# A change to a kernel

A Trainium2 kernel in raw Bass. Each change is traced through the code before it is run; then its result is given, and at the end why.

## The inputs

The reference program's inputs, by name, type and shape:

~~~text
L0_attn_x: float32 [1, 2048, 128]
L0_attn_w: float32 [128]
L0_attn_u: float32 [128]
L0_attn_rk: float32 [128]
L0_attn_rv: float32 [128]
L0_attn_rr: float32 [128]
L0_attn_crk: float32 [128]
L0_attn_crr: float32 [128]
L0_attn_Wk: float32 [128, 128]
L0_attn_Wv: float32 [128, 128]
L0_attn_Wr: float32 [128, 128]
L0_attn_Wck: float32 [512, 128]
L0_attn_Wcv: float32 [128, 512]
L0_attn_Wcr: float32 [128, 128]
L0_attn_ln1_g: float32 [128]
L0_attn_ln1_b: float32 [128]
L0_attn_ln2_g: float32 [128]
L0_attn_ln2_b: float32 [128]
L0_ffn_Wqkv: float32 [6, 128, 3072]
L0_ffn_q_scale: float32 [6, 64]
L0_ffn_k_scale: float32 [6, 64]
L0_ffn_Wo: float32 [6, 1024, 128]
L0_ffn_ln_g: float32 [6, 128]
L0_ffn_ln_b: float32 [6, 128]
L0_ffn_W1: float32 [6, 128, 682]
L0_ffn_b1: float32 [6, 682]
L0_ffn_W2: float32 [6, 341, 128]
L0_ffn_b2: float32 [6, 128]
L1_attn_Wk: float32 [32, 128]
L1_attn_Wv: float32 [32, 128]
L1_attn_Wq: float32 [32, 128]
L1_attn_Wo: float32 [128, 32]
L1_attn_ckw: float32 [32, 4]
L1_attn_ckb: float32 [32]
L1_attn_cvw: float32 [32, 4]
L1_attn_cvb: float32 [32]
L1_attn_cqw: float32 [32, 4]
L1_attn_cqb: float32 [32]
L1_attn_mW1: float32 [32, 32]
L1_attn_mW2: float32 [32, 32]
L1_attn_aW: float32 [32, 128]
L1_attn_ab: float32 [32]
L1_attn_eW: float32 [32, 128]
L1_attn_eb: float32 [32]
L1_attn_tW: float32 [32, 128]
L1_attn_tb: float32 [32]
L1_attn_norm_g: float32 [128]
L1_attn_gW: float32 [128, 128]
L1_attn_gb: float32 [128]
L1_ffn_W1: float32 [128, 512]
L1_ffn_b1: float32 [512]
L1_ffn_A1: float32 [3, 128, 8]
L1_ffn_B1: float32 [3, 8, 512]
L1_ffn_R1: float32 [128, 3]
L1_ffn_W2: float32 [512, 128]
L1_ffn_b2: float32 [128]
L1_ffn_A2: float32 [3, 512, 8]
L1_ffn_B2: float32 [3, 8, 128]
L1_ffn_R2: float32 [512, 3]
L2_attn_w_qkv: float32 [128, 3072]
L2_attn_w_out: float32 [1024, 128]
L2_attn_b_out: float32 [128]
L2_ffn_fast_b: float32 [16, 16]
L2_ffn_w_fc: float32 [512, 128]
L2_ffn_w_proj: float32 [128, 512]
L2_ffn_u: float32 [512, 16]
L2_ffn_v: float32 [16, 128]
L2_ffn_gate: float32 []
L3_attn_qkv_w: float32 [384, 128]
L3_attn_qkv_b: float32 [384]
L3_attn_out_w: float32 [128, 128]
L3_attn_out_b: float32 [128]
L3_attn_decay_alpha: float32 [16]
L3_ffn_W1: float32 [512, 128]
L3_ffn_b1: float32 [512]
L3_ffn_W2: float32 [128, 512]
L3_ffn_b2: float32 [128]
~~~

## The kernel

This version passes the check below. Parts that the changes do not touch are left out, as marked.

~~~python
from contextlib import ExitStack
import numpy as np
import concourse.bass as bass
from concourse import mybir
ALU = mybir.AluOpType
ACT = mybir.ActivationFunctionType
AX = mybir.AxisListType
F32 = mybir.dt.float32
BF16 = mybir.dt.bfloat16
P = 128
T = 2048
CH = 512
NCH = T // CH
NB = T // P
# ... lines 15 to 18 left out
class Steps:
    def __init__(self, eng, sem):
        self.eng, self.sem, self.n = eng, sem, 0
    def __call__(self, ins):
        self.n += 1
        ins.then_inc(self.sem, 1)
        self.eng.wait_ge(self.sem, self.n)
# ... lines 26 to 39 left out
def program(nc, d, out, stages=(0, 1, 2, 3), branches="af"):
    with ExitStack() as ctx:
# ... lines 42 to 46 left out
        def S(name):
            if "_in" in name and name not in whole:
                whole[name] = ctx.enter_context(nc.semaphore(name))
            if name in whole:
                return whole[name]
            mine = named.setdefault(scope["branch"], {})
            if name not in mine:
                mine[name] = SHARED[len(mine)]
            return mine[name]
        def sb(name, shape, dt=F32):
            return ctx.enter_context(nc.sbuf_tensor(name, shape, dt))
        PS = ctx.enter_context(nc.psum_tensor("banks", [P, 8, CH], F32))
        xT = sb("xT", [P, T])
        xn = sb("xn", [P, T])
# ... lines 61 to 65 left out
        def v(name):
            return vec[:, VI[name]:VI[name] + 1]
        def ck(buf, c, n=CH):
            return buf[:, c * n:(c + 1) * n]
# ... lines 70 to 81 left out
        def store_act(act):
            for c in range(NCH):
                act.wait_ge(S("y_turned"), c + 1)
                nc.scalar.activation(xtok[:, 4 * c:4 * c + 4].rearrange("p a b -> p (a b)"), PS[:, c], ACT.Copy).then_inc(S("y_ready"), 1)
# ... lines 86 to 110 left out
        def ln_dve(n, src, xc, std, dst, bank=0, it=0, g=None, b=None):
            dve = nc.vector
            for c in range(NCH):
                dve.wait_ge(S(n + "_mean"), it * NCH + (c + 1))
                nc.vector.tensor_tensor(ck(xc, c), ck(src, c), PS[:, bank + c], ALU.subtract).then_inc(S(n + "_xc"), 1)
            for c in range(NCH):
                dve.wait_ge(S(n + "_rstd"), it * NCH + (c + 1))
                if g is None:
                    nc.vector.tensor_tensor(ck(dst, c), ck(xc, c), ck(std, c), ALU.mult).then_inc(S(n + "_out"), 1)
                else:
                    nc.vector.tensor_tensor(ck(xc, c), ck(xc, c), ck(std, c), ALU.mult).then_inc(S(n + "_xhat"), 1)
                    dve.wait_ge(S(n + "_xhat"), it * NCH + (c + 1))
                    nc.vector.tensor_scalar(ck(dst, c), ck(xc, c), g, b, ALU.mult, ALU.add).then_inc(S(n + "_out"), 1)
        def branch_end(eng, k):
            eng.drain().then_inc(S("branch_end"), 1)
            eng.wait_ge(S("branch_end"), 5 * k)
            if eng is nc.gpsimd:
                eng.sem_clear(range(SHARED[0].num, SHARED[-1].num + 1)).then_inc(S("cleared"), 1)
            eng.wait_ge(S("cleared"), k)
            eng.drain()
# ... lines 131 to 213 left out
        def lf_loads_sp(sp):
            first = bass.ds(0, 1)
# ... lines 216 to 298 left out
        def rw_pe(pe):
# ... lines 300 to 304 left out
            def centre0(c):
                pe.wait_ge(S("rw_made"), 1)
                pe.wait_ge(S("xT_ready"), c + 1)
                nc.tensor.matmul(PS[:, 4 + c], rw_iavg, ck(xT, c), start=True, stop=True).then_inc(S("ln0_xc"), 1)
# ... lines 309 to 440 left out
        def rw_act(act):
            def tables(name):
                nc.scalar.preload_act_table_set(name)
            def load(c):
                act.wait_ge(S("x_turned"), c + 1)
                nc.scalar.activation(ck(xT, c), PS[:, c], ACT.Copy).then_inc(S("xT_ready"), 1)
# ... lines 447 to 595 left out
        def rw_dve(dve):
            st = Steps(dve, S("rw_step"))
            def xhat1(c):
                dve.wait_ge(S("ln0_rstd"), c + 1)
                nc.vector.tensor_tensor(ck(xn, c), PS[:, 4 + c], ck(z_std, c), ALU.mult).then_inc(S("ln0_out"), 1)
                dve.wait_ge(S("rw_rstd1"), c + 1)
                dve.wait_ge(S("ln0_out"), c + 1)
                nc.vector.tensor_tensor(sh(rw_cur, c), ck(xn, c), ck(z_sq, c), ALU.mult).then_inc(S("rw_xh1"), 1)
# ... lines 604 to 617 left out
            def gap(c):
                if c >= 2:
                    dve.wait_ge(S("rw_share"), c - 1)
                nc.vector.tensor_tensor(rw_gap[:, c % 2], ck(rw_M, c), PS[:, BK], ALU.subtract).then_inc(S("rw_gap"), 1)
            def newer(c):
                nc.vector.tensor_tensor(rw_e2[:, c % 2], PS[:, BK], sh(rw_M, c), ALU.subtract).then_inc(S("rw_newer"), 1)
            def older(c):
                nc.vector.tensor_tensor(rw_e1[:, c % 2], ck(rw_M, c), sh(rw_M, c), ALU.subtract).then_inc(S("rw_older"), 1)
# ... lines 626 to 654 left out
            def x1(c):
                nc.vector.tensor_tensor(ck(rw_x1, c), rw_y[:, c % 2], ck(xn, c), ALU.add).then_inc(S("rw_x1"), 1)
# ... lines 657 to 681 left out
            def done(c):
                dve.wait_ge(S("rw_rv"), c + 1)
                nc.vector.tensor_tensor(ck(xT, c), ck(xT, c), rw_out[:, c % 2], ALU.add).then_inc(S("x_attn0"), 1)
# ... lines 685 to 690 left out
            nc.vector.tensor_tensor(rw_iavg, ident, avg, ALU.subtract).then_inc(S("rw_made"), 1)
# ... lines 692 to 694 left out
            nc.vector.tensor_tensor(rw_wr[:, 1], ck(rw_w, 2, P), rw_wr[:, 0], ALU.subtract).then_inc(S("rw_made"), 1)
# ... lines 696 to 803 left out
        def lf_pe(pe):
# ... lines 805 to 849 left out
            def scores(n, l, end, half):
                if half == 0:
# ... lines 852 to 859 left out
                    pe.sem_inc(S("lf_masking"), 1)
# ... lines 861 to 962 left out
        def lf_act(act):
            def block_in(n, l):
# ... lines 965 to 969 left out
                nc.scalar.activation(lf_xb[0:DH, n % 4], lf_y[0:DH, 1 + t * P:1 + (t + 1) * P], ACT.Copy).then_inc(S("lf_xb"), 1)
                nc.scalar.activation(lf_xb[DH:P, n % 4], lf_y[DH:P, t * P:(t + 1) * P], ACT.Copy).then_inc(S("lf_xb"), 1)
# ... lines 972 to 986 left out
            def keep_q(n, l):
                if n >= 2:
                    act.wait_ge(S("lf_s"), l * NB + (n - 1))
                for j in range(2):
                    act.wait_ge(S("lf_tq"), l * 2 * NB + (2 * n + j + 1))
                    nc.scalar.activation(lf_qT[n % 2][:, 4 * j:4 * j + 4].rearrange("p a b -> p (a b)"), PS[:, 6 + j], ACT.Copy, scale=8.0).then_inc(S("lf_qT"), 1)
            def keep_k(n, l):
# ... lines 994 to 996 left out
                nc.scalar.activation(lf_kT[(n + 1) % 2][:, :, 0:WIN], k[:, :, P - WIN:P], ACT.Copy, scale=lf_one[:, 0:1]).then_inc(S("lf_kT"), 1)
            def keep_v(n, l):
# ... lines 999 to 1005 left out
                nc.scalar.activation(lf_V[n % 4], PS[:, 6:8].rearrange("p a b -> p (a b)"), ACT.Copy).then_inc(S("lf_v"), 1)
# ... lines 1007 to 1010 left out
            def keep_o(n, l):
# ... lines 1012 to 1014 left out
                nc.scalar.activation(lf_OT[n % 2].rearrange("p a (w q) -> p w a q", q=2 * WIN), PS[:, 0:2].rearrange("p w (a q) -> p w a q", q=2 * WIN),
                                     ACT.Copy).then_inc(S("lf_ot"), 1)
            def shifted(c, l):
# ... lines 1018 to 1021 left out
                nc.scalar.activation(lf_xc[0:DH], ck(lf_y2[:, 1:T + 1], f)[0:DH], ACT.Copy).then_inc(S("lf_xs"), 1)
                nc.scalar.activation(lf_xc[DH:P], ck(lf_y2, f)[DH:P], ACT.Copy).then_inc(S("lf_xs"), 1)
# ... lines 1024 to 1080 left out
        def lf_dve(dve):
            st = Steps(dve, S("lf_step"))
            st(nc.vector.memset(lf_y[:, 0:1], 0.0))
            for c in range(NCH):
                nc.vector.tensor_copy(ck(lf_y[:, 1:T + 1], c), ck(xn, c)).then_inc(S("lf_y"), 1)
# ... lines 1086 to 1118 left out
            def soft(n, l):
# ... lines 1120 to 1123 left out
                nc.vector.tensor_tensor(lf_E, s, lf_st[:, 0].unsqueeze(2).broadcast_to([P, HEADS, 2 * WIN]), ALU.subtract).then_inc(S("lf_sub"), 1)
# ... lines 1125 to 1142 left out
            def centre(c, l):
                dve.wait_ge(S("lf_mean"), l * NCH + (c + 1))
                nc.vector.tensor_tensor(lf_xc, lf_xc, PS[:, 6], ALU.subtract).then_inc(S("lf_xc"), 1)
# ... lines 1146 to 1193 left out
            for c in range(NCH):
                dve.wait_ge(S("lf_y"), DEPTH * NCH + c + 1)
                nc.vector.tensor_tensor(ck(xT, c), ck(xT, c), ck(lf_y[:, 1:T + 1], c), ALU.add).then_inc(S("x_ffn0"), 1)
# ... lines 1197 to 1282 left out
        def tf_pe(L):
            def f(pe):
# ... lines 1285 to 1292 left out
                for c in range(NCH):
                    for m in range(HT):
# ... lines 1295 to 1297 left out
                        nc.tensor.matmul(PS[:, m], tf_inT[:, m], ck(xn, c), start=True, stop=True).then_inc(S(n + "hmm"), 1)
# ... lines 1299 to 1307 left out
        def tf_fast_act(act):
            act.wait_ge(S("tf2_fv"), 1)
            nc.scalar.activation(tf_fv[0:16], PS[0:16, 0, 0:P], ACT.Copy).then_inc(S("tf2_fv_kept"), 1)
            act.wait_ge(S("tf2_uv"), 1)
            nc.scalar.activation(tf_uv.rearrange("p a b -> p (a b)"), PS[:, 1], ACT.Copy, scale=tf_gate).then_inc(S("tf2_uv_kept"), 1)
        def tf_turned_act(act, L):
            for j, t in enumerate((tf_inT, tf_outT)):
                act.wait_ge(S(f"tf{L}_turned"), j + 1)
                nc.scalar.activation(t.rearrange("p a b -> p (a b)"), PS[:, 2 + j], ACT.Copy).then_inc(S(f"tf{L}_wT"), 1)
# ... lines 1317 to 1331 left out
        def tf_early_dve(dve, L):
# ... lines 1333 to 1361 left out
            nc.vector.scalar_tensor_tensor(out=tf_tern[:, 1], in0=tf_out, scalar=tf_half[:, HT:HT + 1], in1=tf_abs[:, 1], op0=ALU.is_gt, op1=ALU.subtract).then_inc(S(n + "tern"), 1)
        def tf_dve(L, aside=None):
            def f(dve):
                n = f"tf{L}_"
                def add(c):
                    dve.wait_ge(S(n + "o"), c + 1)
                    a, op = (tf_scale[:, HT:HT + 1], ALU.mult) if L == 2 else (v("l3b2"), ALU.add)
                    nc.vector.scalar_tensor_tensor(out=ck(xT, c), in0=PS[:, 4 + c % 2], scalar=a, in1=ck(xT, c), op0=op, op1=ALU.add).then_inc(S(n + "x"), 1)
# ... lines 1370 to 1455 left out
        def at_pe(pe):
# ... lines 1457 to 1468 left out
            def turn(l, i):
# ... lines 1470 to 1474 left out
                for h in range(2):
                    if b == 0:
                        pe.wait_ge(S("at_exp"), l * 64 + (2 * (2 * c + x) + h + 1))
                        pe.sem_inc(S("at_turning"), 1)
                    elif h == 0:
                        pe.sem_inc(S("at_turning"), 1)
# ... lines 1481 to 1583 left out
        def at_act(act):
# ... lines 1585 to 1591 left out
            def turned(l, i):
# ... lines 1593 to 1596 left out
                nc.scalar.activation(at_PT[x][:, :, 4 * b:4 * b + n, t % 2 * P + at_D:(t % 2 + 1) * P],
                                     PS[:, 5, 0:n * P].rearrange("p (h a b) -> p h a b", h=2, b=at_D), ACT.Copy).then_inc(S("at_ptB"), 1)
            def inverse(l, q):
# ... lines 1600 to 1602 left out
                nc.scalar.activation(at_R, PS[:, 7], ACT.Copy).then_inc(S("at_rk"), 1)
            def made(l, c, i):
                take(at_made(c, i), l * 24 + (12 * (c // 8 + 1) + at_made(c, i) + 1), (c // 8 + 1) % 2)
            def take(u, n, p, bank=7):
# ... lines 1607 to 1610 left out
                if j == 0:
                    nc.scalar.activation(ck(at_q[p], g), PS[:, bank], ACT.Copy, scale=at_w[:, 3 * P:3 * P + 1]).then_inc(S("at_q"), 1)
                else:
                    nc.scalar.activation(at_V[p][:, 4 * g:4 * g + 4].rearrange("p a b -> p (a b)"), PS[:, bank], ACT.Copy).then_inc(S("at_v"), 1)
# ... lines 1615 to 1716 left out
        def at_pool(pool):
            def widen(l, q):
# ... lines 1719 to 1721 left out
                pool.sem_inc(S("at_widening"), 1)
# ... lines 1723 to 1730 left out
        MD, MC = 32, 64
# ... lines 1732 to 1785 left out
        s0, rest, end = slice(0, 1), slice(1, MC), slice(MC - 1, MC)
# ... lines 1787 to 1812 left out
        def tt_pe(pe):
            def projected(c):
                pe.wait_ge(S("ln1_out"), c + 1)
                nc.tensor.matmul(PS[:, c], tt_w[:, 0:P], ck(xn, c), start=True, stop=True).then_inc(S("tt_kvq"), 1)
                nc.tensor.matmul(PS[0:96, 4 + c], tt_w[:, P:P + 96], ck(xn, c), start=True, stop=True).then_inc(S("tt_gates"), 1)
# ... lines 1818 to 1822 left out
            def tokens(c, bank, first, last):
# ... lines 1824 to 1831 left out
                m.then_inc(S("tt_turned"), last - first)
# ... lines 1833 to 1837 left out
            def key_query(c, bank, first, last):
# ... lines 1839 to 1843 left out
                m.then_inc(S("tt_kq"), last - first)
# ... lines 1845 to 1853 left out
            def gates(c):
                pe.wait_ge(S("tt_oln"), c + 1)
                nc.tensor.matmul(PS[:, c], tt_gw, ck(xn, c), start=True, stop=True).then_inc(S("tt_og"), 1)
# ... lines 1857 to 2033 left out
        def tt_act(act):
            gb = tt_cw[0:96, 5:6]
            def inputs(c):
                act.wait_ge(S("tt_kvq"), c + 1)
                nc.scalar.activation(ck(tt_xp[:, 3:T + 3], c), PS[:, c], ACT.Copy).then_inc(S("tt_xp"), 1)
# ... lines 2039 to 2052 left out
            def keep_a(c, bank):
                nc.scalar.activation(part(tt_X, top, c)[:, :, s0], of_bank(top, bank)[:, :, s0], ACT.Identity, scale=-1.0, bias=1.0)
                nc.scalar.activation(part(tt_a, tok, c)[:, :, rest], of_bank(tok, bank)[:, :, rest], ACT.Identity, scale=-1.0, bias=1.0)
                nc.scalar.activation(part(tt_a, key, c)[:, :, rest], of_bank(tok, bank)[:, :, rest], ACT.Identity, scale=-1.0, bias=1.0).then_inc(S("tt_aa"), 1)
            def queries(c):
                act.wait_ge(S("tt_conv"), c + 1)
                nc.scalar.activation(ck(tt_q0, c)[lo], ck(tt_c, c)[hi], ACT.Copy).then_inc(S("tt_q0"), 1)
            def keep_tokens(c, bank):
# ... lines 2061 to 2065 left out
                nc.scalar.activation(tt_vt[tok, of(c)], z[:, :, 0:32], ACT.Copy).then_inc(S("tt_vt"), 1)
            def rows_ab(c):
                act.wait_ge(S("tt_scan"), 2 * c + 2)
                nc.scalar.activation(tt_RR[key, of(c)], part(tt_Y, tok, c), ACT.Copy).then_inc(S("tt_rows"), 1)
            def experts_turned(c):
                act.wait_ge(S("mo_tz"), c + 1)
                o = slice(64 * (c % 2), 64 * (c % 2) + 32)
                nc.scalar.activation(mo_zT0[o, c // 2], PS[o, 4 + c // 2], ACT.Copy).then_inc(S("mo_zT"), 1)
# ... lines 2074 to 2119 left out
            def keep(c):
# ... lines 2121 to 2123 left out
                nc.scalar.activation(mo_zp[:, c % 2], PS[:, c % 2], ACT.Copy).then_inc(S("mo_zp"), 1)
# ... lines 2125 to 2127 left out
            def turned(c):
# ... lines 2129 to 2132 left out
                nc.scalar.activation(mo_zT[o], PS[o, 1], ACT.Copy).then_inc(S("mo_zT"), 1)
            def outs(c):
                act.wait_ge(S("tt_o"), c + 1)
                nc.scalar.activation(ck(tt_osq, c), PS[:, c], ACT.Square).then_inc(S("tt_osq"), 1)
                nc.scalar.activation(ck(tt_o, c), PS[:, c], ACT.Copy, scale=v("norm_g")).then_inc(S("tt_okept"), 1)
# ... lines 2138 to 2142 left out
            def grad(n, p, ret):
# ... lines 2144 to 2149 left out
                nc.scalar.activation(tt_dpf[lo], PS[lo, 1, 0:MC], ACT.Copy).then_inc(S("tt_dpf"), 1)
# ... lines 2151 to 2160 left out
                nc.scalar.activation(tt_T[1 - p][key, 32:96], PS[key, 2, 0:64], ACT.Copy).then_inc(S("tt_w2"), 1)
            def ret(n, p, j):
# ... lines 2163 to 2165 left out
                else:
                    act.wait_ge(S("tt_rout"), n + 1)
                    nc.scalar.activation(one(tt_ret, lo, n), PS[lo, 3, 128:192], ACT.Copy).then_inc(S("tt_ret"), 1)
# ... lines 2169 to 2194 left out
        def tt_dve(dve):
# ... lines 2196 to 2199 left out
            def logits(z, g, st_, k):
# ... lines 2201 to 2203 left out
                nc.vector.tensor_tensor(g, z[:, :, ER:EZ], st_[:, 0].unsqueeze(2).broadcast_to([P, st_.shape[2], EX]), ALU.subtract).then_inc(S("mo_sub"), 1)
# ... lines 2205 to 2227 left out
            def added(c, bank):
                dve.wait_ge(S("mo_out"), c + 1)
                nc.vector.scalar_tensor_tensor(out=ck(xT, c), in0=PS[:, bank], scalar=v("l1b2"), in1=ck(xT, c), op0=ALU.add, op1=ALU.add).then_inc(S("x_ffn1"), 1)
# ... lines 2231 to 2238 left out
            def scaled(c):
# ... lines 2240 to 2242 left out
                nc.vector.tensor_tensor(ck(xT, c), ck(xT, c), ck(tt_o, c), ALU.add).then_inc(S("x_attn1"), 1)
# ... lines 2244 to 2341 left out
            def grad(n, p, ret):
# ... lines 2343 to 2352 left out
                nc.vector.scalar_tensor_tensor(out=tt_A[tok], in0=tt_tanh[tok], scalar=1.0, in1=z[tok, 64:96], op0=ALU.subtract, op1=ALU.mult).then_inc(S("tt_A"), 1)
                dve.wait_ge(S("tt_A"), n + 1)
                nc.vector.tensor_tensor(tt_B[tok], tt_tanh[tok], tt_A[tok], ALU.subtract).then_inc(S("tt_B"), 1)
                dve.wait_ge(S("tt_pt"), n + 1)
                nc.vector.tensor_tensor(z[tok, 32:64], PS[tok, 1, 0:32], tt_vt[tok, n], ALU.subtract).then_inc(S("tt_dpt"), 1)
# ... lines 2358 to 2426 left out
        bi_H, bi_D, bi_G = 16, 8, NCH
        bi_R = bi_H // 2 * bi_G
        bi_QP, bi_KP = (0, 0, 0, 1, 1, 2), (0, 1, 2, 0, 1, 0)
        bi_v = [arena.f32(2 * NB * 32).rearrange("p (h t f) -> p h t f", h=2, t=NB) for _ in range(2)]
        bi_PT = [arena.f32(2 * CH) for _ in range(4)]
        bi_part = [arena.bf16(T) for _ in range(6)]
        bi_va = arena.f32(bi_H * NB * 32).rearrange("p (h t f) -> p h t f", h=bi_H, t=NB)
# ... lines 2434 to 2446 left out
        bi_q, bi_kl, bi_kr = ([bi_feat[:, (2 * x + p) * T // 2:(2 * x + p + 1) * T // 2].bitcast(BF16) for p in range(2)] for x in range(3))
        bi_wqk = arena.f32(2 * P)
        bi_bqk = arena.f32(2)
        bi_wv = arena.f32(bi_H * 32)
        bi_woT = arena.f32(P)
        bi_bv = arena.f32(1)
        bi_bo = arena.f32(1)
        bi_wo = [arena.f32(P) for _ in range(2)]
# ... lines 2455 to 2466 left out
        bi_q32, bi_k32 = z_xc, z_sq
        bi_own = slice(32, 38)
        bi_seq = [(x, n) for n in range(16) for x in ("SL" if n != 13 else "SLM")]
        bi_LEAD = 5
        def bi_rounds(eng, first, rnd, last):
            first()
            rnd(0, 0, 0, 2, False)
            with eng.Fori(0, bi_R // 8 - 1) as i:
# ... lines 2475 to 2478 left out
            last(bi_R)
# ... lines 2480 to 2495 left out
        bi_fq = nc.dram_tensor("features_q", (54, bi_H, T), BF16, kind="Internal").ap()
        bi_fk = nc.dram_tensor("features_k", (48, bi_H, T), BF16, kind="Internal").ap()
        bi_fj = nc.dram_tensor("features_j", (2, 3, 2 * bi_H, T), BF16, kind="Internal").ap()
        def bi_feature(sp, dst, src):
            sp.dma_start(dst, src).then_inc(S("bi_feat_in"), 16)
        def bi_early_sp(sp):
            for n, t in (("alpha", bi_alpha), ("row", bi_row), ("off", bi_offs), ("tri", bi_tri), ("wqk", bi_wqk), ("bqk", bi_bqk), ("wv", bi_wv), ("woT", bi_woT), ("bv", bi_bv)):
                sp.dma_start(t, d["at3_" + n]).then_inc(S("bi_const_in"), 16)
            for m in range(3):
                sp.wait_ge(S("bi_jparts"), m + 1)
                t = bi_part[6 + m]
                for s in range(2):
                    bi_feature(sp, bi_fj[s, m], t[32 * s:32 * s + 32])
                    bi_feature(sp, bi_fq[32 + 3 * s + m], t[64 + 16 * s:80 + 16 * s])
                if m == 0:
                    sp.wait_ge(S("bi_zeroed"), 1)
                    for p in range(2):
                        for o in (0, 64):
                            bi_feature(sp, bi_q[p][o + 54:o + 60], t[96:102])
                            bi_feature(sp, bi_kl[p][o + 32:o + 38], t[102:108])
                            bi_feature(sp, bi_kr[p][o + 32:o + 38], t[108:114])
        def bi_load_q(eng, k, p, x):
            h, o = bass.ds(k * 2 + x, 1), 64 * x
            eng.dma_start(bi_q[p][o:o + 54], bi_fq[:, h].rearrange("r o t -> (r o) t")).then_inc(S(f"bi_head_in{p}"), 16)
        def bi_load_k(eng, k, p, x):
            h, o = bass.ds(k * 2 + x, 1), 64 * x
            for s, t in enumerate((bi_kl[p], bi_kr[p])):
                for to, part in ((slice(o, o + 32), bi_fk[0:32, h]), (slice(o + 38, o + 54), bi_fk[32:48, h])):
                    eng.dma_start(t[to], part.rearrange("r o t -> (r o) t")).then_inc(S(f"bi_head_in{p}"), 16)
        def bi_load_j(eng, k, p, x):
            h, o = bass.ds(k * 2 + x, 1), 64 * x
            for s, t in enumerate((bi_kl[p], bi_kr[p])):
                eng.dma_start(t[o + 54:o + 60], bi_fj[s].rearrange("m (r h) t -> (m r) h t", r=2)[:, h].rearrange("r o t -> (r o) t")).then_inc(S(f"bi_head_in{p}"), 16)
        def bi_load_v(eng, k, p):
# ... lines 2530 to 2563 stand in the diff
                for x in range(2):
                    bi_load_q(sp, k, p, x)
                    bi_load_k(sp, k, p, x)
                    bi_load_j(sp, k, p, x)
                bi_load_v(sp, k, p)
                bi_load_wo(sp, k, p)
            bi_load_q(sp, 1, 1, 0)
            bi_load_k(sp, 1, 1, 0)
            bi_load_q(sp, 1, 1, 1)
            bi_load_k(sp, 1, 1, 1)
            with sp.Fori(1, bi_H // 4) as i:
                for p in range(2):
                    sp.wait_ge(S("bi_pj"), i * 8 + (4 * p - 4))
                    load(i * 2 + p, p)
            sp.wait_ge(S("bi_head_in1"), bi_H // 4 * 256)
# ... lines 2579 to 2599 stand in the diff
                p, G = bi_at(j)
                t, c = divmod(u, 4)
                o = (4 * G + t) * P
                n = CH if c < G else 0 if c > G else (t + 1) * P
                if n:
                    for h in range(2):
                        m = nc.tensor.matmul(PS[:, 2 * slot + h, 0:n], bi_q[p][rows(h), o:o + P], bi_kl[p][rows(h), c * CH:c * CH + n], start=True, stop=c < G)
# ... lines 2607 to 2610 left out
                if n < CH:
                    for h in range(2):
                        m = nc.tensor.matmul(PS[:, 2 * slot + h, n:CH], bi_q[p][rows(h), o:o + P], bi_kr[p][rows(h), c * CH + n:(c + 1) * CH], start=True, stop=True)
                m.then_inc(S("bi_lg"), 1)
            def scores(j, k, slot):
# ... lines 2616 to 2618 left out
                if n < CH:
                    for h in range(2):
                        m = nc.tensor.matmul(PS[:, 2 * slot + h, n:CH], bi_kl[p][rows(h), k * P:(k + 1) * P], bi_q[p][rows(h), o + n:o + CH], start=True, stop=k // 4 < G)
# ... lines 2622 to 2625 left out
                if n:
                    for h in range(2):
                        m = nc.tensor.matmul(PS[:, 2 * slot + h, 0:n], bi_kr[p][rows(h), k * P:(k + 1) * P], bi_q[p][rows(h), o:o + n], start=True, stop=True)
# ... lines 2629 to 2636 left out
            def values(r, j, k, x):
# ... lines 2638 to 2640 left out
                for h in range(2):
                    for y in range(2):
                        c = 2 * h + y
                        m = nc.tensor.matmul(PS[32 * c:32 * c + 32, 6, 256 * x:256 * x + 256], bi_v[p][:, h, k + y], bi_PT[(k + y) % 4][:, h * CH + 256 * x:h * CH + 256 * x + 256],
# ... lines 2645 to 2657 left out
            def project(r, j):
                p, G = bi_at(j)
                pe.wait_ge(S("bi_on"), 1 + r + 1)
                nc.tensor.matmul(PS[:, 7], bi_wo[p], bi_on, start=True, stop=True).then_inc(S("bi_pj"), 1)
# ... lines 2662 to 2671 left out
            def rnd(r, j, pair, ahead, dn):
                for n in range(16):
# ... lines 2674 to 2689 left out
                        pe.wait_ge(S("bi_rk"), r + 0)
                        project(r - 1, j - 1)
                    if not ahead and n == 15:
                        pe.wait_ge(S("bi_ex"), r * 16 + 13)
                        tf_mean_pe(pe)
                    x = bi_ahead(r, j, ahead, n)
# ... lines 2696 to 2702 stand in the diff
                    if n == 13 and ahead:
# ... lines 2704 to 2721 stand in the diff
                    values(r - 1, r - 1, 14, x)
                pe.wait_ge(S("bi_x"), r)
                sums(r - 1)
                inverse(r - 1)
                tf_turn_pe(pe, 3)
                pe.wait_ge(S("bi_rk"), r)
                project(r - 1, r - 1)
            bi_rounds(pe, first, rnd, last)
        def bi_early_act(act):
            act.wait_ge(S("bi_const_in"), 16 * 9)
            nc.scalar.activation(bi_tmp[:, 0], bi_alpha, ACT.Abs).then_inc(S("bi_sp1"), 1)
            act.wait_ge(S("bi_sp1"), 1)
            nc.scalar.activation(bi_tmp[:, 0], bi_tmp[:, 0], ACT.Exp, scale=-1.0).then_inc(S("bi_sp2"), 1)
            act.wait_ge(S("bi_sp2"), 1)
            nc.scalar.activation(bi_tmp[:, 1], bi_tmp[:, 0], ACT.Ln, bias=1.0).then_inc(S("bi_sp3"), 1)
            nc.scalar.activation(bi_idb, ident, ACT.Copy).then_inc(S("bi_idb"), 1)
# ... lines 2738 to 2751 stand in the diff
                for h in range(2):
                    o = slice(64 * h + bi_own.start, 64 * h + bi_own.stop)
                    nc.scalar.activation(ck(bi_q[p], G)[o], PS[o, 2 * bi_slot("M", 13)], ACT.Copy).then_inc(S("bi_fr"), 1)
            def out_(r):
                act.wait_ge(S("bi_pv"), r * 8 + 8)
                act.wait_ge(S("bi_on"), 1 + r + 0)
                nc.scalar.activation(bi_ob, PS[:, 6], ACT.Copy).then_inc(S("bi_ok"), 1)
            def inverse(r):
                act.wait_ge(S("bi_iv"), r + 1)
                nc.scalar.activation(bi_rb, PS[:, 7], ACT.Copy).then_inc(S("bi_rk"), 1)
            def projected(r):
                act.wait_ge(S("bi_pj"), r + 1)
                act.wait_ge(S("bi_xa"), 1 + r + 0)
                nc.scalar.activation(bi_pb, PS[:, 7], ACT.Copy).then_inc(S("bi_x"), 1)
# ... lines 2766 to 2783 left out
            def first():
                act.sem_inc(S("bi_x"), 1)
                shift(0, 0)
            def last(r):
# ... lines 2788 to 2791 left out
            bi_rounds(act, first, rnd, last)
        def bi_early_dve(dve):
# ... lines 2794 to 2797 left out
            st(nc.vector.memset(bi_alpha[96:P, bi_H:bi_H + 1], 1.0))
            a2 = bi_alpha[:, 0:bi_H].rearrange("p (a b) -> p a b", b=2)
            st(nc.vector.tensor_copy(bi_slope[:, :, 6:8], a2))
            for x in range(3):
                st(nc.vector.tensor_copy(bi_cut, bi_alpha[:, 0:bi_H]))
                st(nc.vector.tensor_copy(bi_slope[:, :, 2 * x:2 * x + 2], bi_cut.rearrange("p (a b) -> p a b", b=2)))
                st(nc.vector.tensor_tensor(a2, a2, bi_slope[:, :, 2 * x:2 * x + 2], ALU.subtract))
            for h in range(2):
                r = slice(64 * h, 64 * h + 64)
                st(nc.vector.tensor_copy(bi_slope[r, :, 8:11], bi_slope[r, :, 0:6].rearrange("p a (x h) -> p a x h", h=2)[:, :, :, h]))
            nc.vector.tensor_scalar(bi_row, bi_row, bi_alpha[:, bi_H:bi_H + 1], None, ALU.mult).then_inc(S("bi_row"), 1)
        def bi_dve(dve):
            st = Steps(dve, S("bi_step"))
            def slopes(k, p):
                nc.vector.tensor_copy(bi_a[p].unsqueeze(1), bi_slope[:, k]).then_inc(S("bi_sa"), 1)
            def distances(n, p):
# ... lines 2814 to 2841 stand in the diff
                nc.vector.tensor_reduce(bi_max[j % 2][:, t, :, c], PS[:, 2 * slot:2 * slot + 2], AX.X, ALU.max).then_inc(S("bi_mx"), 1)
            def top(r, j):
                dve.wait_ge(S("bi_mx"), r * 16 + 16)
                if not isinstance(r, int) or r >= 1:
                    dve.wait_ge(S("bi_less"), r + 0)
                nc.vector.tensor_reduce(bi_mx8, bi_max[j % 2].rearrange("p t h c -> p (t h) c"), AX.X, ALU.max).then_inc(S("bi_top"), 1)
            def reciprocals(r):
# ... lines 2849 to 2851 left out
                nc.vector.tensor_reduce(bi_sum, PS[:, 7].rearrange("p (b h g f) -> p b h g f", b=4, h=2, g=2)[:, :, :, :, bi_D], AX.X, ALU.add).then_inc(S("bi_ss"), 1)
# ... lines 2853 to 2864 left out
                    if ahead and n == 15 - bi_LEAD:
                        top(r + 1, j + 1)
                    if dn and n == 5:
                        reciprocals(r - 1)
            def first():
# ... lines 2870 to 2877 stand in the diff
            bi_rounds(dve, first, rnd, last)
        def bi_early_pool(pool):
            nc.gpsimd.memset(bi_zero, 0.0).then_inc(S("bi_blank"), 1)
            nc.gpsimd.memset(bi_s3, 0.0).then_inc(S("bi_blank"), 1)
            nc.gpsimd.memset(bi_feat, 0.0).then_inc(S("bi_zeroed"), 1)
            pool.wait_ge(S("bi_row"), 1)
            for p in range(3):
                part = bi_part[6 + p]
                nc.gpsimd.tensor_copy(part, bi_row).then_inc(S("bi_jparts"), 1)
                pool.wait_ge(S("bi_jparts"), p + 1)
                if p < 2:
                    nc.gpsimd.tensor_tensor(bi_row, bi_row, part, ALU.subtract).then_inc(S("bi_jrest"), 1)
                    pool.wait_ge(S("bi_jrest"), p + 1)
        def bi_pool(pool):
# ... lines 2892 to 2896 left out
            def widen(r):
# ... lines 2898 to 2900 left out
                pool.sem_inc(S("bi_widening"), 1)
# ... lines 2902 to 2907 left out
            def add(r, j):
                p, G = bi_at(j)
                pool.wait_ge(S("bi_x"), 1 + r + 1)
                nc.gpsimd.tensor_tensor(ck(xT, G), ck(xT, G), bi_pb, ALU.add).then_inc(S("bi_xa"), 1)
            def split(r, j):
# ... lines 2913 to 2923 left out
                nc.gpsimd.tensor_tensor(s4, bi_si[p][:, G % 2].rearrange("p (s a) -> p s a", s=2), bi_mx8.rearrange("p t h -> p (t h)").unsqueeze(1).broadcast_to([P, 2, 8]),
                                        ALU.subtract).then_inc(S("bi_less"), 1)
                pool.wait_ge(S("bi_less"), r + 1)
                step(nc.gpsimd.tensor_tensor(to(0), s4, zero, ALU.add), 1)
                step(nc.gpsimd.tensor_tensor(s4, s4, to(0), ALU.subtract), 2)
                step(nc.gpsimd.tensor_tensor(to(1), s4, zero, ALU.add), 3)
                step(nc.gpsimd.tensor_tensor(s4, s4, to(1), ALU.subtract), 4)
                step(nc.gpsimd.tensor_tensor(to(2), s4, zero, ALU.add), 5)
                pool.sem_inc(S("bi_split"), 1)
# ... lines 2933 to 2941 left out
                if ahead:
                    split(r + 1, j + 1)
                if dn:
                    add(r - 1, j - 1)
            def first():
# ... lines 2947 to 2952 stand in the diff
            def last(r):
                widen(r - 1)
                pool.wait_ge(S("bi_xa"), r)
                normalise(r - 1)
                add(r - 1, r - 1)
            bi_rounds(pool, first, rnd, last)
        block = ctx.enter_context(nc.Block())
        def none(eng):
            pass
        def after(first, second):
            def both(eng):
                first(eng)
                second(eng)
# ... lines 2966 to 2970 left out
        def branches_of(eng, which, norm):
            k = 0
            for L in stages:
                for b in branches:
# ... lines 2975 to 2977 left out
                    if L and b == branches[0]:
                        norm(L)
                        if eng is nc.vector or eng is nc.gpsimd and L > 1:
                            eng.wait_ge(S(f"ln{L}_out"), NCH)
                    PARTS[L, b][which](eng)
                    k += 1
                    branch_end(eng, k)
# ... lines 2985 to 2990 left out
        def _(pe):
            branches_of(pe, 1, lambda L: ln_pe(f"ln{L}", xT, z_sq, bank=4))
# ... lines 2993 to 2998 left out
        def _(dve):
            branches_of(dve, 3, lambda L: ln_dve(f"ln{L}", xT, z_xc, z_std, xn, bank=4))
# ... lines 3001 to 3003 left out
def layout(**i):
    f = {k: np.asarray(a) for k, a in i.items()}
    rows = {"l1b2": "L1_ffn_b2", "l2bout": "L2_attn_b_out", "l3outb": "L3_attn_out_b", "l3b2": "L3_ffn_b2",
# ... lines 3007 to 3125 left out
~~~

## The check

Each version is built for the chip and then run in the instruction-level simulator with its race detector on. The run must end, and the outputs must be finite and agree with the reference within bounds. A version can fail by a data race, a semaphore race, a deadlock, NaN or inf, wrong values, a read of memory that it has not written, or a refusal by the build. The simulator fills memory that was never written with NaN and refuses most reads of bytes that still belong to an earlier tile.

## Change 1, to the kernel above

~~~diff
--- before.py
+++ after.py
@@ -2530,34 +2530,50 @@
             eng.dma_start(bi_v[p], bi_va[:, bass.ds(k * 2, 2)]).then_inc(S(f"bi_head_in{p}"), 16)
         def bi_load_wo(eng, k, p):
             eng.dma_start(bi_wo[p], d["at3_wo"][bass.ds(k, 1)].rearrange("o p f -> (o p) f")).then_inc(S(f"bi_head_in{p}"), 16)
+        def bi_row_of(j):
+            return 8 * j + (6 if j >= 4 else 0)
+        def bi_k_first(eng, t, m):
+            for j in range(6):
+                if bi_KP[j] == m:
+                    for x in range(2):
+                        o = 64 * x + bi_row_of(j)
+                        eng.dma_start(t[o:o + bi_D], bi_part[3 + m][bi_D * x:bi_D * x + bi_D]).then_inc(S("bi_first_in"), 16)
         def bi_sp(sp):
             sp.wait_ge(S("bi_feat_in"), 16 * 24)
-            for p in range(2):
-                bi_load_wo(sp, p, p)
-                for x in range(2):
-                    bi_load_j(sp, p, p, x)
-            first, rest = slice(0, 2), slice(2, bi_H)
-            def q_part(j, h, sem):
-                sp.wait_ge(S("bi_parts"), bi_QP[j] + 1)
-                o = 8 * j + (6 if j >= 4 else 0)
-                sp.dma_start(bi_fq[o:o + bi_D, h].rearrange("e h t -> h e t"), bi_part[bi_QP[j]][bi_D * h.start:bi_D * h.stop]).then_inc(S(sem), 16)
-            def k_part(j, h, sem):
-                sp.wait_ge(S("bi_parts"), bi_KP[j] + 4)
-                sp.dma_start(bi_fk[8 * j:8 * j + bi_D, h].rearrange("e h t -> h e t"), bi_part[3 + bi_KP[j]][bi_D * h.start:bi_D * h.stop]).then_inc(S(sem), 16)
+            sp.dma_start(bi_wo[0], d["at3_wo"][0]).then_inc(S("bi_first_in"), 16)
+            for x in range(2):
+                for s, t in enumerate((bi_kl[0], bi_kr[0])):
+                    sp.dma_start(t[64 * x + 54:64 * x + 60], bi_fj[s].rearrange("m (r h) t -> (m r) h t", r=2)[:, x]).then_inc(S("bi_first_in"), 16)
+                sp.dma_start(bi_q[0][64 * x + bi_own.start:64 * x + bi_own.stop], bi_fq[bi_own, x]).then_inc(S("bi_first_in"), 16)
+            bi_load_wo(sp, 1, 1)
+            for x in range(2):
+                bi_load_j(sp, 1, 1, x)
+            def q_first(m, t, sem):
+                for j in range(6):
+                    if bi_QP[j] == m:
+                        for x in range(2):
+                            o = 64 * x + bi_row_of(j)
+                            sp.dma_start(bi_q[0][o:o + bi_D, t], bi_part[m][bi_D * x:bi_D * x + bi_D, t]).then_inc(S(sem), 16)
+            for m in range(3):
+                sp.wait_ge(S("bi_qp0"), m + 1)
+                q_first(m, slice(0, CH), "bi_first_in")
+            for m in range(3):
+                sp.wait_ge(S("bi_kp"), m + 1)
+                bi_k_first(sp, bi_kl[0], m)
+            sp.wait_ge(S("bi_qp"), 3)
+            for m in range(3):
+                q_first(m, slice(CH, 2 * CH), "bi_second_in")
+            rest = slice(2, bi_H)
             for j in range(6):
-                q_part(j, first, "bi_feat_in")
-            for j in (0, 3, 5, 1, 4, 2):
-                k_part(j, first, "bi_feat_in")
-            sp.wait_ge(S("bi_feat_in"), 16 * 36)
-            sp.sem_inc(S("bi_written"), 1)
-            bi_load_q(sp, 0, 0, 0)
-            bi_load_k(sp, 0, 0, 0)
-            sp.wait_ge(S("bi_va"), NB)
+                sp.dma_start(bi_fk[8 * j:8 * j + bi_D, rest].rearrange("e h t -> h e t"), bi_part[3 + bi_KP[j]][2 * bi_D:P]).then_inc(S("bi_rest_in"), 16)
+            sp.wait_ge(S("bi_qp"), 9)
+            for m in range(3):
+                q_first(m, slice(2 * CH, T), "bi_second_in")
             sp.wait_ge(S("bi_ones"), 1)
-            bi_load_v(sp, 0, 0)
+            sp.dma_start(bi_v[0], bi_va[:, 0:2]).then_inc(S("bi_values_in"), 16)
             for j in range(6):
-                q_part(j, rest, "bi_rest_in")
-                k_part(j, rest, "bi_rest_in")
+                o = bi_row_of(j)
+                sp.dma_start(bi_fq[o:o + bi_D, rest].rearrange("e h t -> h e t"), bi_part[bi_QP[j]][2 * bi_D:P]).then_inc(S("bi_rest_in"), 16)
             bi_load_v(sp, 1, 1)
             sp.wait_ge(S("bi_rest_in"), 16 * 12)
             def load(k, p):
@@ -2579,21 +2595,18 @@
             tf_early_sp(3)(sp)
         def bi_pe(pe):
             pe.wait_ge(S("bi_const_in"), 16 * 9)
-            for x in range(2):
-                for c in range(NCH):
-                    if x == 0:
-                        pe.wait_ge(S("ln3_out"), c + 1)
-                    nc.tensor.matmul(PS[:, 4 * x + c], ck(bi_wqk, x, P), ck(xn, c), start=True, stop=True).then_inc(S("bi_qk"), 1)
-            for t in range(NB):
-                if t < 4:
-                    pe.wait_ge(S("bi_q32"), t + 1)
+            for c in range(NCH):
+                pe.wait_ge(S("ln3_out"), c + 1)
+                nc.tensor.matmul(PS[:, 4 + c], ck(bi_wqk, 1, P), ck(xn, c), start=True, stop=True).then_inc(S("bi_kmm"), 1)
+                nc.tensor.matmul(PS[:, c], ck(bi_wqk, 0, P), ck(xn, c), start=True, stop=True).then_inc(S("bi_qmm"), 1)
+            def token_values(t):
+                if t < 2:
+                    pe.wait_ge(S("bi_k32"), t + 3)
                 else:
-                    pe.wait_ge(S("bi_va"), t - 3)
-                nc.tensor.matmul(PS[:, t % 4], ck(xn, t, P), bi_wv, start=True, stop=True).then_inc(S("bi_vmm"), 1)
-            pe.wait_ge(S("bi_k32"), NCH)
-            nc.tensor.matmul(PS[:, 7, 0:1], bi_woT, bi_bv, start=True, stop=True).then_inc(S("bi_bvo"), 1)
-            pe.wait_ge(S("bi_bo"), 1)
-            pe.wait_ge(S("bi_va"), NB)
+                    pe.wait_ge(S("bi_va"), t - 1)
+                nc.tensor.matmul(PS[:, 6 + t % 2], ck(xn, t, P), bi_wv, start=True, stop=True).then_inc(S("bi_vmm"), 1)
+            for t in range(12):
+                token_values(t)
             def rows(h):
                 return slice(64 * h, 64 * h + 64)
             def logits(j, u, slot):
@@ -2696,7 +2709,7 @@
                     if x:
                         if x[2] == 0 and x[1] % 4 == 0:
                             q, f = x[1] // 4, pair + (j + 2) // 8
-                            pe.wait_ge(S(f"bi_head_in{q}"), f * 256 + 256)
+                            pe.wait_ge(S(f"bi_head_in{q}"), f * 256 + 256 * q)
                             pe.wait_ge(S("bi_ai"), f * 2 + (q + 1))
                         free(r, "L", n, ahead, dn)
                         logits(x[1], x[2], bi_slot("L", n))
@@ -2704,18 +2717,27 @@
                         free(r, "M", n, ahead, dn)
                         shift(r + 1, bi_slot("M", n))
             def first():
-                pe.wait_ge(S("bi_head_in0"), 256)
+                pe.wait_ge(S("bi_first_in"), 16 * 43)
                 pe.wait_ge(S("bi_ai"), 1)
+                pe.wait_ge(S("bi_q32"), NCH)
                 for u in range(16):
                     if u >= 3:
                         pe.wait_ge(S("bi_mx"), u - 2)
                     logits(0, u, u % 3)
+                    if u in (4, 7, 10, 13):
+                        token_values(12 + (u - 4) // 3)
+                pe.wait_ge(S("bi_va"), NB)
+                nc.tensor.matmul(PS[:, 7, 0:1], bi_woT, bi_bv, start=True, stop=True).then_inc(S("bi_bvo"), 1)
                 pe.wait_ge(S("bi_mx"), 16)
                 shift(0, bi_slot("M", 13))
+                pe.wait_ge(S("bi_second_in"), 16 * 12)
                 for u in range(bi_LEAD):
                     if u >= 2:
                         pe.wait_ge(S("bi_mx"), 16 + u - 1)
                     logits(1, u, 2 * (u % 2))
+                pe.wait_ge(S("bi_second_in"), 16 * 24)
+                pe.wait_ge(S("bi_values_in"), 16)
+                pe.wait_ge(S("bi_bo"), 1)
             def last(r):
                 values(r - 1, r - 1, 12, 1)
                 for x in range(2):
@@ -2738,14 +2760,18 @@
             nc.scalar.activation(bi_trib, bi_tri[:, 0:4 * P], ACT.Copy).then_inc(S("bi_idb"), 1)
         def bi_act(act):
             for c in range(NCH):
-                act.wait_ge(S("bi_qk"), 4 + c + 1)
+                act.wait_ge(S("bi_kmm"), c + 1)
                 nc.scalar.activation(ck(bi_k32, c), PS[:, 4 + c], ACT.Identity, bias=bi_bqk[:, 1:2]).then_inc(S("bi_k32"), 1)
-            for t in range(NB):
-                act.wait_ge(S("bi_vmm"), t + 1)
-                nc.scalar.activation(bi_va[:, :, t], PS[:, t % 4].rearrange("p (h f) -> p h f", f=32), ACT.Copy).then_inc(S("bi_va"), 1)
-            act.wait_ge(S("bi_written"), 1)
-            bi_load_q(act, 0, 0, 1)
-            bi_load_k(act, 0, 0, 1)
+            def keep_values(first, last):
+                for t in range(first, last):
+                    act.wait_ge(S("bi_vmm"), t + 1)
+                    nc.scalar.activation(bi_va[:, :, t], PS[:, 6 + t % 2].rearrange("p (h f) -> p h f", f=32), ACT.Copy).then_inc(S("bi_va"), 1)
+            keep_values(0, 3)
+            for m in range(3):
+                act.wait_ge(S("bi_kp"), m + 1)
+                bi_k_first(act, bi_kr[0], m)
+                keep_values(3 * m + 3, 3 * m + 6)
+            keep_values(12, NB)
             def shift(r, j):
                 p, G = bi_at(j)
                 act.wait_ge(S("bi_sh"), r + 1)
@@ -2814,28 +2840,24 @@
                 dve.wait_ge(S("bi_sa"), n + 1)
                 nc.vector.tensor_tensor(bi_si[p].rearrange("p a (s h) -> p (a s) h", h=2), bi_offs.rearrange("p (a h) -> p a h", h=2),
                                         bi_a[p][:, 6:8].unsqueeze(1).broadcast_to([P, 16, 2]), ALU.mult).then_inc(S("bi_sd"), 1)
+            def cut(parts, f, done):
+                for p, dst in enumerate(parts):
+                    nc.vector.tensor_copy(dst, f).then_inc(S(done), 1)
+                    dve.wait_ge(S(done), p + 1)
+                    if p < 2:
+                        st(nc.vector.tensor_tensor(f, f, dst, ALU.subtract))
+            def scaled_q(c):
+                dve.wait_ge(S("bi_qmm"), c + 1)
+                nc.vector.tensor_scalar(ck(bi_q32, c), PS[:, c], bi_bqk[:, 0:1], bi_D ** -0.5, ALU.add, ALU.mult).then_inc(S("bi_q32"), 1)
+                dve.wait_ge(S("bi_q32"), c + 1)
+            scaled_q(0)
+            cut([ck(t, 0) for t in bi_part[0:3]], ck(bi_q32, 0), "bi_qp0")
             slopes(bass.ds(0, 1), 0)
             distances(0, 0)
-            def cut(k, f):
-                for p in range(3):
-                    dst = bi_part[3 * k + p]
-                    nc.vector.tensor_copy(dst, f).then_inc(S("bi_parts"), 1)
-                    dve.wait_ge(S("bi_parts"), 3 * k + p + 1)
-                    if p < 2:
-                        st(nc.vector.tensor_tensor(f, f, dst, ALU.subtract))
-            for c in range(NCH):
-                dve.wait_ge(S("bi_qk"), c + 1)
-                nc.vector.tensor_scalar(ck(bi_q32, c), PS[:, c], bi_bqk[:, 0:1], bi_D ** -0.5, ALU.add, ALU.mult).then_inc(S("bi_q32"), 1)
-            dve.wait_ge(S("bi_q32"), NCH)
-            cut(0, bi_q32)
             dve.wait_ge(S("bi_k32"), NCH)
-            cut(1, bi_k32)
-            dve.wait_ge(S("bi_va"), NB)
-            nc.vector.memset(bi_va.rearrange("p h t f -> p (h t) f")[:, :, bi_D:bi_D + 1], 1.0).then_inc(S("bi_ones"), 1)
-            dve.wait_ge(S("bi_bvo"), 1)
-            nc.vector.tensor_tensor(bi_bo, PS[:, 7, 0:1], v("l3outb"), ALU.add).then_inc(S("bi_bo"), 1)
-            dve.wait_ge(S("bi_bo"), 1)
-            nc.vector.tensor_scalar(xT[:, :], xT[:, :], bi_bo, None, ALU.add).then_inc(S("bi_xb"), 1)
+            cut(bi_part[3:6], bi_k32, "bi_kp")
+            for c in range(1, NCH):
+                scaled_q(c)
             def maxima(n, j, u, slot):
                 t, c = divmod(u, 4)
                 dve.wait_ge(S("bi_lg"), n + 1)
@@ -2870,8 +2892,12 @@
                 for u in range(16):
                     maxima(u, 0, u, u % 3)
                 top(0, 0)
+                dve.wait_ge(S("bi_bvo"), 1)
+                nc.vector.tensor_tensor(bi_bo, PS[:, 7, 0:1], v("l3outb"), ALU.add).then_inc(S("bi_bo"), 1)
                 for u in range(bi_LEAD):
                     maxima(16 + u, 1, u, 2 * (u % 2))
+                dve.wait_ge(S("bi_bo"), 1)
+                nc.vector.tensor_scalar(xT[:, :], xT[:, :], bi_bo, None, ALU.add).then_inc(S("bi_xb"), 1)
             def last(r):
                 tf_early_dve(dve, 3)
                 reciprocals(r - 1)
@@ -2947,6 +2973,17 @@
                 pool.sem_inc(S("bi_on"), 1)
                 pool.sem_inc(S("bi_xa"), 1)
                 slopes(0, 0)
+                for c in range(1, NCH):
+                    q = ck(bi_q32, c)
+                    pool.wait_ge(S("bi_q32"), c + 1)
+                    for p in range(3):
+                        nc.gpsimd.tensor_copy(ck(bi_part[p], c), q).then_inc(S("bi_qp"), 1)
+                        pool.wait_ge(S("bi_qp"), 3 * c + p - 2)
+                        if p < 2:
+                            nc.gpsimd.tensor_tensor(q, q, ck(bi_part[p], c), ALU.subtract).then_inc(S("bi_qrest"), 1)
+                            pool.wait_ge(S("bi_qrest"), 2 * c + p - 1)
+                pool.wait_ge(S("bi_va"), NB)
+                nc.gpsimd.memset(bi_va.rearrange("p h t f -> p (h t) f")[:, :, bi_D:bi_D + 1], 1.0).then_inc(S("bi_ones"), 1)
                 pool.wait_ge(S("bi_sd"), 1)
                 split(0, 0)
                 pool.wait_ge(S("bi_xb"), 1)
~~~

### Trace

1. The hunks, in order.
- `bi_sp`: pair 0 no longer goes through DRAM. Pieces of `bi_part` go straight into `bi_q[0]` and `bi_kl[0]`. New DMA semaphores are `bi_first_in`, `bi_second_in` and `bi_values_in`. `bi_rest_in` keeps the DRAM writes for heads 2 to 15.
- `bi_pe` head: `bi_qk` splits into `bi_kmm` (banks 4 to 7) and `bi_qmm` (banks 0 to 3). Token values move to banks 6 and 7.
- `rnd`: the wait on `bi_head_in0` drops by 256.
- `first` on PE: new waits, four late token matmuls, and the `bi_bvo` matmul in bank 7.
- `bi_act`: `keep_values` in pieces, with DMAs into `bi_kr[0]` between them.
- `bi_dve`: `cut` takes q chunk 0 and all of k; `bi_bo` and `bi_xb` move into `first`.
- Pool `first`: cuts q chunks 1 to 3 (`bi_qp`, `bi_qrest`) and writes the ones column.

2. Does `pe.wait_ge(S("bi_first_in"), 16 * 43)` count right? The weight is 1 DMA. Each x has two j loads and one own-row load, so 6 more make 7. `q_first` over three m covers six j and two x, 12 more, 19. `bi_k_first` on SP gives 12, 31, and on ACT 12, 43. The wait asks for the full total, so every DMA must finish whichever queue issued it. Closed.

3. Rows. `bi_row_of` gives 0, 8, 16, 24, 38, 46. The old path put q rows 32 to 53 straight across, and k rows 32 to 47 at `o + 38`. These agree. Own rows 32 to 37 come from `bi_fq[bi_own, x]`, whose early DMAs are covered by `bi_feat_in` 16*24 on SP. Rows 54 to 59 of `bi_kl[0]` and `bi_kr[0]` come from `bi_fj`. The own rows and the rows `q_first` writes are disjoint. Slices such as `bi_part[m][8x:8x+8, t]` are SBUF to SBUF with one partition step in dim 0, which is legal.

4. Bank reuse at the start. `kmm` of chunk c writes bank 4+c after `ln3_out` c+1, when the mean in that bank has been used; the body of `ln_pe` is left out. Token t=0 writes bank 6 after `bi_k32` 3, and t=1 writes bank 7 after `bi_k32` 4. For t=2 the wait is `bi_va` 1, so bank 6 has been read; for t=15 it is `bi_va` 14, so t=13 has left bank 7. Logits use slots 0 to 2, banks 0 to 5: `bi_q32` 4 frees banks 0 to 3 and `bi_k32` 4 frees banks 4 and 5. The late tokens at u=4, 7, 10, 13 use banks 6 and 7. Closed.

5. `bi_bvo` writes bank 7 after `bi_va` 16. DVE reads it after `bi_bvo`, and PE waits on `bi_bo` before leaving `first`. In between, `shift` uses slot `bi_slot("M", 13)`, whose body is left out; logits(1) use slots 0 and 2, which is consistent with slot 1.

6. Can the engines block each other? PE reaches token 11 needing `bi_va` 10. ACT gives that after `bi_kp` 3, which DVE gives after `bi_k32` 4 and its chunk-0 cut. Beyond `kmm` and `qmm` this needs from PE only tokens 0 to 9, which it issues before token 11. In `first`, `first_in` depends on `bi_qp0` and `bi_kp`, already covered. At u=4, token 12 needs `bi_va` 11, and ACT then takes 12 to 15. DVE takes 16 maxima, `top`, then waits for `bi_bvo`, which PE sends after `bi_va` 16 without waiting on the later maxima. Pool needs `bi_q32`, then `bi_va` 16, then `bi_sd`. SP needs `bi_qp` 9 and `bi_ones`. No cycle appears in the printed lines.

7. Pool counts. At c=1 the `bi_qp` waits are 1, 2, 3 and the `bi_qrest` waits 1, 2. At c=2 they are 4, 5, 6 and 3, 4. At c=3 they end at 9 and 6. Each read-after-write has its wait, as the Trainium skill's GPSIMD page asks where cores could differ. Operands are SBUF only. SP reads chunk 1 after `bi_qp` 3 and chunks 2 and 3 after 9. The ones memset follows `bi_va` 16, and `bi_v[0]` loads after `bi_ones`. Closed.

8. ACT now writes `bi_kr[0]` without waiting on SP, where it formerly waited on `bi_written`. Is it ordered after the Pool memset of `bi_feat`? The early parts' placement is in left-out lines. If they belong to an earlier branch, `branch_end` orders the memset. This stays undecided and is not used.

9. `rnd` waits `f * 256 + 256 * q` on `bi_head_in{q}`. For q=0 the first counted load is pair 2, giving 256 at f=1. For q=1 pair 1 gives 1 wo, 4 j, 2 q, 8 k and 1 v, that is 16 DMAs, 256 at f=0. The next load waits on `bi_pj`. Closed.

10. `bi_second_in` has two levels. SP issues 12 DMAs for chunk 1:
`q_first(m, slice(CH, 2 * CH), "bi_second_in")`
After six `bi_rest_in` issues and `sp.wait_ge(S("bi_qp"), 9)`, it issues 12 more on the same semaphore:
`q_first(m, slice(2 * CH, T), "bi_second_in")`
PE waits `16 * 12` before logits(1), then `16 * 24` after them. Must the first 12 be complete before the second 12 can increment?

11. Between the groups SP has only the wait on `bi_qp` 9. That counts Pool's cuts, which depend on `bi_q32`, and says nothing about the first group's completion. SP never waits on `bi_second_in`. PE's wait for 192 does not hold SP back either; nothing PE sends after that wait is needed by SP before the second group. So both groups can be in flight together.

12. Does one queue save it? The Trainium skill's DMA page says completion is not FIFO per issuing engine, and warns that two in-flight DMAs sharing a semaphore let a wait pass on the later one's increments. It also says that on HWDGE a DMA using k engines posts 16 − k at once. Taking the 8-partition side as the slowest dim, k is at most 8, so each later DMA contributes at least 8 before any data lands. With 11 first-group DMAs done, 176, the twelfth at 8, and one second-group DMA at 8, the total is 192 while chunk 1 is incomplete. The wait can be met by different increments.

13. The other new DMA semaphores differ: `bi_first_in`, `bi_values_in` and `bi_rest_in` are each waited only at their full total. The partial wait on `bi_second_in` is the exception. Its consequence would be logits(1) reading `bi_q[0]` chunk 1 while it is being written, a data race behind the semaphore fault.

14. Weighing. Banks, row maps, counts and progress close on the printed lines. The `bi_kr` ordering rests on unseen placement. The wait at `16 * 12` is not tied to the twelve DMAs it means, and nothing orders the second group behind it. The expected first failure is a semaphore race on `bi_second_in`, with the data race as its consequence. The remaining doubt is whether the detector treats the single SP queue as ordered.

Verdict before the run: it fails with a semaphore race (chance of passing: 20 in 100).

### Result

The version failed with a semaphore race.

~~~text
SemaphoreRace: PE (I-13587) waits for semaphore $238 bi_second_in >= 192, which can be met by SP (I-744) (incremented it to 16), SP (I-745) (incremented it to 32), SP (I-746) (incremented it to 48), SP (I-747) (incremented it to 64), SP (I-748) (incremented it to 80), SP (I-749) (incremented it to 96), SP (I-750) (incremented it to 112), SP (I-751) (incremented it to 128), SP (I-752) (incremented it to 144), SP (I-753) (incremented it to 160), SP (I-754) (incremented it to 176), SP (I-755) (incremented it to 192) and also by SP (I-763) (incremented it to 208), SP (I-764) (incremented it to 224), SP (I-765) (incremented it to 240), SP (I-766) (incremented it to 256), SP (I-767) (incremented it to 272), SP (I-768) (incremented it to 288), SP (I-769) (incremented it to 304), SP (I-770) (incremented it to 320), SP (I-771) (incremented it to 336), SP (I-772) (incremented it to 352), SP (I-773
~~~

## Trying a fix

Steps 10 to 12 found this fault. PE's `bi_second_in` >= 192 can be met by the intended I-744 to I-755 or by I-763 onwards, the list being cut after I-773. SP must see the first 192 land before it issues the second group.

~~~diff
--- before.py
+++ after.py
@@ -2568,4 +2568,5 @@
                 sp.dma_start(bi_fk[8 * j:8 * j + bi_D, rest].rearrange("e h t -> h e t"), bi_part[3 + bi_KP[j]][2 * bi_D:P]).then_inc(S("bi_rest_in"), 16)
             sp.wait_ge(S("bi_qp"), 9)
+            sp.wait_ge(S("bi_second_in"), 16 * 12)
             for m in range(3):
                 q_first(m, slice(2 * CH, T), "bi_second_in")
~~~

At SP's new wait only the first 12 DMAs have been issued on `bi_second_in`, so 192 means all of them. Each later increment is then ordered after those that PE's wait counts. SP waits only on its own DMAs, so no cycle appears, and no semaphore is added. The later PE wait still totals 384. The main risk is a data race hidden until now, above all in the early placement behind `bi_kr[0]` or in left-out bank uses. Chance of passing: 77 in 100.

The patched version passed the check.

The run confirms that SP's wait clears the report and that no other fault stops this version; it was not run on a chip. The patch cures the fault: `bi_second_in` cannot pass 192 until the twelve chunk-1 DMAs have landed. It gives up the overlap of the two groups, and the SP loads and writes issued after them are held back too. SP's wait is not the only possible cure: a semaphore of its own for the second group would also tie each of PE's waits to its own DMAs.

## Why change 1 failed

The rule is the one that the Trainium skill's DMA page states: completion is not FIFO per issuing engine, so a partial count shared by DMAs in flight does not name the DMAs that filled it. A partial level is safe when the later increments are ordered after those it counts, or after the wait itself.

Before the change PE waited for the whole 256 of `bi_head_in0` ahead of its first logits. `bi_feat_in` had two levels, but SP waited for `16 * 24` before it issued the next twelve.

By that page a chip could start logits on chunk-1 columns of `bi_q[0]` still landing; not run on a chip.

The trace in hindsight. Steps 10 to 12 decided it, and they hold. Step 1 says too broadly that pair 0 no longer goes through DRAM: its own rows still come from `bi_fq` and its k rows 54 to 59 from `bi_fj`, as step 3 says. Step 13 wrongly counts `bi_rest_in` among the new semaphores, though the kernel before the change already has it, waited at the same `16 * 12`. The recounts hold: 43 first loads, 12 plus 12 on `bi_second_in`, 176 + 8 + 8 = 192. The result settles the doubt in step 14: for PE's wait the detector does not take the increments of these two groups as ordered by the one SP queue. The data race of step 13 would follow from the same wait; the message does not report it, and the patched version passes without one. Step 8's doubt about `bi_kr` rests on left-out placement; the patched version keeps those lines and nothing is reported. Steps 4 and 5 lean on the left-out bodies of `ln_pe` and `bi_slot`.

To carry over. When a change puts two groups of DMAs on one semaphore with a wait at each level, check that the issuing engine cannot start the second group before the first has reached its full count; one queue does not give that order.
